# A change to a kernel

A Trainium2 kernel in Tile for eight cores. Each change is traced through the code before it is run; then its result is given, and at the end why.

## The inputs

From the reference program:

~~~python
kernel_name = 'mk_decoder_preln_d1_seqx_r4_4657a9'
~~~

The reference program's inputs, by name, type and shape, before any split over the cores:

~~~text
x: bfloat16 [8, 256, 512]
ctx_2048: bfloat16 [8, 256, 512]
L0_attn_in_proj_w: bfloat16 [10272, 512]
L0_attn_conv_w: bfloat16 [6144, 1, 4]
L0_attn_conv_b: bfloat16 [6144]
L0_attn_dt_bias: bfloat16 [32]
L0_attn_A_log: bfloat16 [32]
L0_attn_D: bfloat16 [32]
L0_attn_norm_w: bfloat16 [4096]
L0_attn_out_proj_w: bfloat16 [512, 4096]
L0_ffn_gate_up_proj: bfloat16 [4, 512, 1024]
L0_ffn_down_proj: bfloat16 [4, 512, 512]
~~~

## The kernel

This version passes the check below.

~~~python
import numpy as np
from contextlib import ExitStack
import concourse.bass as bass
import concourse.tile as tile
from concourse import mybir
from concourse.libnrt import ArmIdentity, logical_to_physical_core_id
from concourse.replica_groups import get_dma_mask_from_physical
ALL = ("core_a", "core_b", "hbm")
F32 = mybir.dt.float32
BF = mybir.dt.bfloat16
ACT = mybir.ActivationFunctionType
OP = mybir.AluOpType
AX = mybir.AxisListType
def input_shard_spec():
    return {"x": (ALL, None, None), "ctx_2048": (ALL, None, None)}
def _consts():
    ident = np.eye(128, dtype=np.float32)
    U = np.triu(np.ones((128, 128), np.float32))
    am = np.zeros((128, 128), np.float32)
    bm = np.zeros((128, 128), np.float32)
    for k in range(32):
        for i in range(4):
            am[96 + k, 4 * k + i] = 2.0 ** (30 * i)
            bm[96 + k, 4 * k + i] = -(2.0 ** (-14 - 30 * i))
        bm[96 + k, : 4 * k] = -(2.0**20)
    P = np.zeros((128, 128), np.float32)
    for tok in range(128):
        P[tok, (tok % 4) * 32 + tok // 4] = 1
    sel = np.zeros((128, 32), np.float32)
    for k in range(96):
        sel[k, k % 32] = 1
    bo = np.kron(np.eye(4), np.ones((32, 32))).astype(np.float32)
    mm = np.zeros((128, 4, 4), np.float32)
    for i in range(80):
        if i % 64 < 16:
            mm[i, (i % 64) // 4, i % 4] = 1
    return np.concatenate([ident, U, np.ones((128, 128), np.float32), bm, P, sel, bo, mm.reshape(128, 16), am], 1)
def kernel(tc, ins, outs):
    nc = tc.nc
    out = outs[0]
    x, ctx = ins["x"], ins["ctx_2048"]
    w_in, conv_w, conv_b = ins["L0_attn_in_proj_w"], ins["L0_attn_conv_w"], ins["L0_attn_conv_b"]
    w_out = ins["L0_attn_out_proj_w"]
    gup, dwn = ins["L0_ffn_gate_up_proj"], ins["L0_ffn_down_proj"]
    cnp = _consts()
    CW = cnp.shape[1]
    cd = nc.inline_tensor(cnp.astype(mybir.dt.np(BF)), name="kconst")
    V, S, G, T = nc.vector, nc.scalar, nc.gpsimd, nc.tensor
    with ExitStack() as st:
        cp = st.enter_context(tc.sbuf_pool(name="const", bufs=1))
        ps = st.enter_context(tc.psum_pool(name="ps", bufs=1))
        def bank(tag, bufs, shape, dt=F32, name=None):
            return ps.tile(shape, dt, name=name or tag, tag=tag, bufs=bufs)
        ET = mybir.EngineType
        st.enter_context(tc.manual_schedule(engines={ET.SP, ET.PE, ET.DVE, ET.Activation, ET.Pool}))
        def load_w(r0, R):
            w = wp.tile([128, 4, R], BF, name="w%d" % R, tag="w%d" % R, bufs=(1 if R == 32 else NW))
            nc.sync.dma_start_transpose(out=w[:], in_=w_in[r0 : r0 + R, :])
            return w
        NW = 8
        x_sb = cp.tile([128, 2, 512], BF, name="x_sb")
        S.dma_start(out=x_sb[:], in_=x[0].rearrange("(t p) e -> p t e", p=128))
        cst = cp.tile([128, CW], BF, name="cst")
        S.dma_start(out=cst[:], in_=cd[:, :])
        prm = cp.tile([48, 768], BF, name="prm")
        G.memset(prm[:, 640:768], 0.0)
        rows = cp.tile([128, 96], BF, name="rows")
        ctx_sb = cp.tile([128, 2, 512], BF, name="ctx_sb")
        cz = cp.tile([128, 8, 512], BF, name="cz")
        G.memset(cz[:], 0.0)
        wk = st.enter_context(tc.sbuf_pool(name="wk", bufs=1))
        wp = st.enter_context(tc.sbuf_pool(name="wst", bufs=1))
        wdt = load_w(10240, 32)
        nc.sync.dma_start(out=prm[:, 0:512], in_=conv_w.rearrange("(j p) o k -> j (p o k)", p=128))
        nc.sync.dma_start(out=prm[:, 512:640], in_=conv_b.rearrange("(j p) -> j p", p=128))
        nc.sync.dma_start(out=prm[0:32, 640:768], in_=ins["L0_attn_norm_w"].rearrange("(j p) -> j p", p=128))
        wbc = [load_w(8192, 512)]
        for i, n in enumerate(["L0_attn_dt_bias", "L0_attn_A_log", "L0_attn_D"]):
            nc.sync.dma_start(out=rows[:, 32 * i : 32 * i + 32], in_=ins[n][:].partition_broadcast(128))
        wbc += [load_w(8192 + 512 * i, 512) for i in range(1, 4)]
        wX, wZ, Wo = [], [], []
        for i in range(8):
            wX.append(load_w(4096 + 512 * i, 512))
            wZ.append(load_w(512 * i, 512))
            if i in (0, 2, 4, 7):
                j = min(i // 2, 3)
                wo = wp.tile([128, 8, 512], BF, name="wo", tag="wo", bufs=3)
                Wo.append(wo)
                nc.sync.dma_start_transpose(out=wo[:], in_=w_out[:, 1024 * j : 1024 * j + 1024])
            if i == 1:
                nc.sync.dma_start(out=ctx_sb[:], in_=ctx[0].rearrange("(t p) e -> p t e", p=128))
                for j in range(4):
                    nc.sync.dma_start(out=cz[32 * j : 32 * j + 32].rearrange("p (t j) e -> p t j e", t=2)[:, :, j, :],
                                      in_=ctx[0].rearrange("(t j p) e -> j p t e", t=2, j=4)[j])
        gu, dn = [], []
        for hf in range(2):
            for e in range(4):
                w = wp.tile([128, 4, 512], BF, name="wgu", tag="w512", bufs=NW)
                nc.sync.dma_start(out=w[:], in_=gup[e].rearrange("(k p) f -> p k f", p=128)[:, :, 512 * hf : 512 * hf + 512])
                gu.append(w)
        for q in range(2):
            w = wp.tile([128, 8, 512], BF, name="wo", tag="wo", bufs=3)
            for e in range(2):
                nc.sync.dma_start(out=w[:, 4 * e : 4 * e + 4, :], in_=dwn[2 * q + e].rearrange("(k p) f -> p k f", p=128))
                dn.append(w[:, 4 * e : 4 * e + 4, :])
        ident = cst[:, 0:128]
        Ub = cst[:, 128:384]
        ones_bf = cst[:, 256:384]
        bmask = cst[:, 384:512]
        perm = cst[:, 512:640]
        sel = cst[:, 640:672]
        bones = cst[:, 672:800]
        mm = cst[:, 800:816].rearrange("p (j m) -> p j m", j=4)
        amask = cst[:, 816:944]
        S.preload_act_table_set("natural_log_exp_and_others")
        mhalf = cp.tile([128, 2], F32, name="mhalf")
        V.memset(mhalf[:], -0.5)
        wmt = cp.tile([128, 512], BF, name="wmt")
        V.memset(wmt[:], 0.001)
        xnT = cp.tile([128, 4, 256], BF, name="xnT")
        prT = cp.tile([128, 6, 48], F32, name="prT")
        ndt = cp.tile([128, 2, 32], F32, name="ndt")
        c96 = cp.tile([128, 384], BF, name="c96")
        selm = cp.tile([128, 32, 128], BF, name="selm")
        ctxT = cp.tile([128, 4, 8, 33], BF, name="ctxT")
        mxr = cp.tile([128, 16], BF, name="mxr")
        neg = cp.tile([16, 128], BF, name="neg")
        kmx = cp.tile([128, 2], F32, name="kmx")
        P = [cp.tile([128, 4, 512], BF, name="P%d" % i) for i in range(2)]
        rf = cp.tile([128, 96], F32, name="rf")
        x1 = [cp.tile([128, 512], F32, name="x1_%d" % t) for t in range(2)]
        x2 = [cp.tile([128, 512], F32, name="x2_%d" % t) for t in range(2)]
        qn = [cp.tile([128, 512], BF, name="qn%d" % t) for t in range(2)]
        flag = cp.tile([1, 2], mybir.dt.int32, name="flag")
        GE = (ET.PE, ET.DVE, ET.Activation)
        SC = float(1.0 / np.sqrt(np.float32(32.0)))
        pa = st.enter_context(tc.sbuf_pool(name="pa", bufs=1))
        BC = pa.tile([128, 16, 256], BF, name="BC")
        CBm = pa.tile([128, 8, 384], BF, name="CBm")
        def stats(src, mv, sp):
            stt = sp.tile([128, 6], F32, name="lnst", tag="lnst", bufs=2)
            V.bn_stats(stt[:], src)
            V.bn_aggr(mv, stt[:])
        def rsq(var, n, mul, eps, sp):
            tmp = sp.tile([128, n], F32, name="rst%d" % n, tag="rst%d" % n, bufs=2)
            rs = sp.tile([128, n], F32, name="rsv%d" % n, tag="rsv%d" % n, bufs=2)
            V.tensor_scalar(tmp[:], var, mul, eps, OP.mult, OP.add)
            G.tensor_tensor(rs[:], tmp[:], mhalf[:, 0:n], OP.pow)
            return rs
        def warm(n):
            d = bank("a", 3, [128, 512], name="warm")
            for _ in range(n):
                T.matmul(d[:], wmt[:, 0:128], wmt[:], start=True, stop=True)
        zps = []
        for i in range(4):
            zp = pa.tile([128, 2, 260], BF, name="zp%d" % i)
            G.memset(zp[:, :, 0:4], 0.0)
            zps.append(zp)
        xn = pa.tile([128, 2, 512], BF, name="xn")
        mv = pa.tile([128, 2, 2], F32, name="l1mv")
        for t in range(2):
            stats(x_sb[:, t, :], mv[:, t, :], pa)
        rs = rsq(mv[:, :, 1], 2, 1.0, 1e-5, pa)
        warm(6)
        Uf = pa.tile([128, 256], F32, name="Uf")
        V.tensor_copy(Uf[:], Ub)
        for t in range(2):
            V.tensor_scalar(xn[:, t, :], x_sb[:, t, :], mv[:, t, 0:1], rs[:, t : t + 1], OP.subtract, OP.mult)
        tpp = bank("b", 3, [128, 6, 48], BF)
        for k in range(4):
            T.transpose(tpp[:, k, :], prm[:, 0:512].rearrange("j (p k) -> j p k", k=4)[:, :, k], ident[0:48, 0:48])
        T.transpose(tpp[:, 4, :], prm[:, 512:640], ident[0:48, 0:48])
        T.transpose(tpp[:, 5, :], prm[:, 640:768], ident[0:48, 0:48])
        warm(5)
        for t in range(2):
            tp = bank("c", 2, [128, 4, 128], BF)
            for k in range(4):
                T.transpose(tp[:, k, :], xn[:, t, 128 * k : 128 * k + 128], ident)
            if t == 0:
                V.tensor_copy(xnT[:, :, 0:128], tp[:])
            else:
                V.tensor_copy(xnT[:, :, 128:256], tp[:])
        V.tensor_copy(prT[:], tpp[:])
        V.tensor_copy(rf[:], rows[:])
        f = lambda n, sh: pa.tile(sh, F32, name=n, bufs=1)
        eA = f("eA", [128, 32])
        S.activation(eA[:], rf[:, 32:64], ACT.Exp)
        def diag(blk, n):
            dg = pa.tile([128, n, 128], BF, name="dg", tag="dg%d" % n, bufs=4)
            G.affine_select(out=dg[:], in_=prT[:, 0:n, blk : blk + 1].to_broadcast([128, n, 128]),
                            compare_op=OP.is_equal, fill=0.0, base=0, pattern=[[0, n], [-1, 128]], channel_multiplier=1)
            return dg
        def mk_DI(g):
            d = pa.tile([128, 4, 128], BF, name="DIg", tag="DIg", bufs=L + 1)
            for i in range(4):
                h = 4 * g + i
                G.affine_select(out=d[:, i, :], in_=rf[:, 64 + h : 65 + h].to_broadcast([128, 128]),
                                compare_op=OP.is_equal, fill=0.0, base=0, pattern=[[-1, 128]], channel_multiplier=1)
            return d
        def mk_sel(q):
            G.tensor_copy(selm[0:96, 8 * q : 8 * q + 8], sel[0:96, 8 * q : 8 * q + 8, None].to_broadcast([96, 8, 128]))
            G.tensor_copy(selm[96:128, 8 * q : 8 * q + 8], amask[96:128, None, :].to_broadcast([32, 8, 128]))
        dps = bank("c", 2, [128, 2, 32])
        for t in range(2):
            for k in range(4):
                T.matmul(dps[:, t, :], xnT[:, k, 128 * t : 128 * t + 128], wdt[:, k, :], start=(k == 0), stop=(k == 3))
        v = f("v", [128, 2, 32])
        V.tensor_tensor(v[:], dps[:], rf[:, None, 0:32].to_broadcast([128, 2, 32]), OP.add)
        av_ = f("av", [128, 2, 32])
        V.scalar_tensor_tensor(av_[:], v[:], -1.0, v[:], OP.mult, OP.max)
        ev = f("ev", [128, 2, 32])
        S.activation(ev[:], av_[:], ACT.Exp, scale=-1.0)
        lg = f("lg1", [128, 2, 32])
        S.activation(lg[:], ev[:], ACT.Ln, bias=1.0)
        dt_f = f("dtf", [128, 2, 32])
        V.scalar_tensor_tensor(dt_f[:], v[:], 0.0, lg[:], OP.max, OP.add)
        dcl = f("dcl", [128, 2, 32])
        V.tensor_scalar(dcl[:], dt_f[:], 1e-37, None, OP.max)
        ldt = f("ldt", [128, 2, 32])
        S.activation(ldt[:], dcl[:], ACT.Ln)
        a3 = f("a3", [128, 2, 3, 32])
        for t in range(2):
            V.scalar_tensor_tensor(a3[:, t], dt_f[:, t : t + 1, :].to_broadcast([128, 3, 32]), -1.0,
                                   eA[:, None, :].to_broadcast([128, 3, 32]), OP.mult, OP.mult)
        def cums():
            cc = bank("c", 2, [128, 2, 32])
            T.matmul(cc[:, 0, :], Uf[:, 0:128], a3[:, 0, 0, :], start=True, stop=True)
            T.matmul(cc[:, 1, :], Uf[:, 0:128], a3[:, 1, 0, :], start=True, stop=False)
            T.matmul(cc[:, 1, :], Uf[:, 128:256], a3[:, 0, 0, :], start=False, stop=True)
            cr = bank("c", 2, [96, 256])
            a3m = a3[:].rearrange("p t r h -> p t (r h)")
            T.matmul(cr[:], a3m[:, 0, :], Uf[:], start=True, stop=False)
            T.matmul(cr[:, 128:256], a3m[:, 1, :], Uf[:, 0:128], start=False, stop=True)
            V.tensor_tensor(ndt[:], ldt[:], cc[:], OP.subtract)
            H = pa.tile([96, 256], BF, name="cH", bufs=1)
            V.tensor_copy(H[:], cr[:])
            R1 = pa.tile([96, 256], F32, name="cR1", bufs=1)
            V.tensor_tensor(R1[:], cr[:], H[:], OP.subtract)
            V.tensor_copy(c96[0:32, 0:256], H[0:32, :])
            M1 = pa.tile([96, 256], BF, name="cM1", bufs=1)
            V.tensor_copy(M1[:], R1[:])
            V.tensor_tensor(R1[:], R1[:], M1[:], OP.subtract)
            V.tensor_copy(c96[32:64, 0:256], M1[32:64, :])
            V.tensor_copy(c96[64:96, 0:256], R1[64:96, :])
            V.tensor_copy(c96[0:96, 256:384], c96[0:96, 128:256])
        L = 3
        zi = [0]
        def proj(w, pr):
            p = bank("a", 3, [128, 2, 256])
            for b in range(2):
                c0 = (2 * pr + b) * 128
                for k in range(4):
                    T.matmul(p[:, b, :], w[:, k, c0 : c0 + 128], xnT[:, k, :], start=(k == 0), stop=(k == 3))
            return p
        def zpad(p):
            zp = zps[zi[0] % 4]
            zi[0] += 1
            S.copy(zp[:, :, 4:260], p[:])
            return zp
        def dconv(zp, blk0):
            acc = pa.tile([128, 2, 256], BF, name="cacc", tag="cacc", bufs=2)
            for b in range(2):
                blk = blk0 + b
                V.tensor_scalar(acc[:, b, :], zp[:, b, 4:260], prT[:, 3, blk : blk + 1], prT[:, 4, blk : blk + 1], OP.mult, OP.add)
            for k in (2, 1, 0):
                for b in range(2):
                    blk = blk0 + b
                    V.scalar_tensor_tensor(acc[:, b, :], zp[:, b, k + 1 : k + 257], prT[:, k, blk : blk + 1], acc[:, b, :], OP.mult, OP.add)
            return acc
        def bc_pe(i, zp, dgs):
            cv = bank("b", 3, [128, 2, 256])
            for b in range(2):
                for k in range(4):
                    T.matmul(cv[:, b, :], dgs[b][:, k, :], zp[:, b, k + 1 : k + 257], start=(k == 0), stop=(k == 3))
            return cv
        def bc_pe_silu(i, cv):
            for b in range(2):
                blk = 2 * i + b
                S.activation(BC[:, blk, :], cv[:, b, :], ACT.Silu, bias=prT[:, 4, 32 + blk : 33 + blk])
        def x_pe(zp, dgs):
            cv = bank("b", 3, [128, 2, 2, 128], name="xcv")
            for b in range(2):
                for t in range(2):
                    for k in range(4):
                        T.matmul(cv[:, t, b, :], zp[:, b, 128 * t + k + 1 : 128 * t + k + 129], dgs[b][:, k, :], start=(k == 0), stop=False)
                    T.matmul(cv[:, t, b, :], ones_bf, dgs[b][:, 4, :], start=False, stop=True)
            return cv
        def x_tr(acc):
            cv = bank("b", 3, [128, 2, 2, 128], BF, name="xtr")
            for b in range(2):
                for t in range(2):
                    T.transpose(cv[:, t, b, :], acc[:, b, 128 * t : 128 * t + 128], ident)
            return cv
        Xs, zs, Ds, Es, ys, hs = {}, {}, {}, {}, {}, {}
        def bc_exp(g, t):
            h0 = 4 * g
            E = Es[g, t] = pa.tile([128, 4, 128 + 128 * t], BF, name="E%d" % t, tag="E%d" % t, bufs=2 + t)
            if t == 0:
                bc = bank("a", 3, [128, 4, 128])
                for i in range(4):
                    T.matmul(bc[:, i, :], selm[:, h0 + i, :], c96[:, 0:128], start=True, stop=True)
                for i in range(4):
                    S.activation(E[:, i, :], bc[:, i, :], ACT.Exp, bias=ndt[:, 0, h0 + i : h0 + i + 1])
                return
            for j in range(2):
                bc = bank("a", 3, [128, 2, 256])
                for i in range(2):
                    T.matmul(bc[:, i, :], selm[:, h0 + 2 * j + i, :], c96[:, 128:384], start=True, stop=True)
                for i in range(2):
                    h = h0 + 2 * j + i
                    for s in range(2):
                        S.activation(E[:, 2 * j + i, 128 * s : 128 * s + 128], bc[:, i, 128 * s : 128 * s + 128], ACT.Exp, bias=ndt[:, s, h : h + 1])
        def emul(g, t):
            E, g0 = Es[g, t], 4 * (g % 2)
            if t == 0:
                V.tensor_tensor(E[:], E[:], CBm[:, g0 : g0 + 4, 0:128], OP.mult)
                V.tensor_tensor(E[:], E[:], Ds[g][:], OP.add)
                return
            for j in range(2):
                V.tensor_tensor(E[:, 2 * j : 2 * j + 2, :], E[:, 2 * j : 2 * j + 2, :], CBm[:, g0 + 2 * j : g0 + 2 * j + 2, 128:384], OP.mult)
            V.tensor_tensor(E[:, :, 128:256], E[:, :, 128:256], Ds[g][:], OP.add)
        def y_mm(g, t):
            E = Es.pop((g, t))
            y = ys[g, t] = bank("b", 3, [128, 4, 128], name="y")
            for i in range(4):
                for s in range(t + 1):
                    T.matmul(y[:, i, :], Xs[g][:, s, i, :], E[:, i, 128 * s : 128 * s + 128], start=(s == 0), stop=(s == t))
        def gate(g, t, eng=None):
            hT = pa.tile([128, 4, 128], BF, name="hT", tag="hT", bufs=4)
            V.tensor_tensor(hT[:], ys.pop((g, t))[:], zs[g][:, :, 128 * t : 128 * t + 128], OP.mult)
            h2 = pa.tile([128, 4, 128], BF, name="h2", tag="h2", bufs=2)
            (eng or G).tensor_tensor(h2[:], hT[:], hT[:], OP.mult)
            hs[g, t] = (hT, h2)
        def outp(g, t, tag="c"):
            op = bank(tag, 2 if tag == "c" else 3, [128, 512], name="op")
            for i in range(4):
                T.matmul(op[:], hs[g, t][0][:, i, :], Wo[g // 2][:, (4 * g + i) % 8, :], start=(i == 0), stop=(i == 3))
            return op
        def sumsq(l):
            ss = bank("b", 3, [128, len(l)], name="ss")
            for n, (g, t) in enumerate(l):
                h2 = hs.pop((g, t))[1]
                for i in range(4):
                    T.matmul(ss[:, n : n + 1], h2[:, i, :], ones_bf[:, 0:1], start=(i == 0), stop=(i == 3))
            return rsq(ss[:], len(l), 1.0 / 512, 1e-6, pa)
        def acc_x1(g, t, op, rs):
            V.scalar_tensor_tensor(x1[t][:], op[:], rs, x_sb[:, t, :] if g == 0 else x1[t][:], OP.mult, OP.add)
        def cb_mm(g):
            cb = bank("c", 2, [128, 384], name="cb")
            T.matmul(cb[:, 0:256], BC[:, g, 0:128], BC[:, 8 + g, :], start=True, stop=True)
            T.matmul(cb[:, 256:384], BC[:, g, 128:256], BC[:, 8 + g, 128:256], start=True, stop=True)
            V.tensor_copy(CBm[:, g, :], cb[:])
        def mk_dgs(i):
            dgs[i] = [diag(32 + 2 * i, 4), diag(33 + 2 * i, 4)]
        DV = (1, 3)
        dgs, zp, cv = {}, {}, {}
        mk_dgs(0)
        mk_dgs(2)
        zp[0] = zpad(proj(wbc[0], 0))
        zp[1] = zpad(proj(wbc[0], 1))
        a1 = dconv(zp[1], 34)
        cums()
        zp[2] = zpad(proj(wbc[1], 0))
        cv[0] = bc_pe(0, zp[0], dgs[0])
        bc_pe_silu(0, cv[0])
        mk_dgs(4)
        zp[3] = zpad(proj(wbc[1], 1))
        S.activation(BC[:, 2:4, :], a1[:], ACT.Silu)
        cv[2] = bc_pe(2, zp[2], dgs[2])
        bc_pe_silu(2, cv[2])
        mk_dgs(5)
        a3_ = dconv(zp[3], 38)
        zp[4] = zpad(proj(wbc[2], 0))
        zp[5] = zpad(proj(wbc[2], 1))
        mk_dgs(6)
        cv[4] = bc_pe(4, zp[4], dgs[4])
        bc_pe_silu(4, cv[4])
        zp[6] = zpad(proj(wbc[3], 0))
        S.activation(BC[:, 6:8, :], a3_[:], ACT.Silu)
        cv[5] = bc_pe(5, zp[5], dgs[5])
        bc_pe_silu(5, cv[5])
        mk_dgs(7)
        zp[7] = zpad(proj(wbc[3], 1))
        cb_mm(0)
        cb_mm(1)
        cv[6] = bc_pe(6, zp[6], dgs[6])
        bc_pe_silu(6, cv[6])
        xd = {0: [diag(0, 5), diag(1, 5)]}
        G.memset(c96[96:128, 128:256], 0.0)
        G.tensor_copy(c96[96:128, 0:128], bmask[96:128, :])
        G.tensor_copy(c96[96:128, 256:384], bmask[96:128, :])
        mk_sel(0)
        z0 = zpad(proj(wX[0], 0))
        cb_mm(2)
        cb_mm(3)
        cv[7] = bc_pe(7, zp[7], dgs[7])
        bc_pe_silu(7, cv[7])
        k2s = {}
        def attn_ctx(t):
            tp = bank("b", 3, [128, 4, 128], BF)
            for k in range(4):
                T.transpose(tp[:, k, :], ctx_sb[:, t, 128 * k : 128 * k + 128], ident)
            V.tensor_copy(ctxT[:, :, 4 * t : 4 * t + 4, 0:32], tp[:].rearrange("p k (h c) -> p k h c", h=4))
            k2s[t] = pa.tile([128, 512], BF, name="k2", tag="k2", bufs=1)
            V.tensor_tensor(k2s[t][:], ctx_sb[:, t, :], ctx_sb[:, t, :], OP.mult)
        def attn_kb(t):
            kb = bank("b", 3, [128, 512], name="kb")
            T.matmul(kb[:], bones, k2s[t][:], start=True, stop=True)
            V.tensor_reduce(kmx[:, t : t + 1], kb[:], AX.X, OP.max)
        Ds[0] = mk_DI(0)
        for g in range(8):
            todo = [(g - lag, t) for t, lag in ((0, 1), (1, L)) if g - lag >= 0]
            Xs[g] = pa.tile([128, 2, 4, 128], BF, name="Xg", tag="Xg", bufs=L + 1)
            zs[g] = pa.tile([128, 4, 256], BF, name="zg", tag="zg", bufs=L + 1)
            if g > 0:
                z0 = zpad(proj(wX[g], 0))
            z1 = zpad(proj(wX[g], 1))
            if g == 0:
                cb_mm(4)
                cb_mm(5)
            acc = dconv(z1, 4 * g + 2)
            bc_exp(g, 0)
            if g + 1 - L >= 0:
                bc_exp(g + 1 - L, 1)
            for w in todo:
                y_mm(*w)
            cv0 = x_pe(z0, xd.pop(g))
            for w in todo:
                gate(*w)
            pz0 = proj(wZ[g], 0)
            S.activation(Xs[g][:, :, 0:2, :], cv0[:], ACT.Silu)
            S.activation(zs[g][:, 0:2, :], pz0[:], ACT.Silu)
            pz1 = proj(wZ[g], 1)
            S.activation(zs[g][:, 2:4, :], pz1[:], ACT.Silu)
            ops = []
            if todo:
                ops.append(outp(*todo[0]))
            cv1 = x_tr(acc)
            S.activation(Xs[g][:, :, 2:4, :], cv1[:], ACT.Silu)
            if len(todo) > 1:
                ops.append(outp(*todo[1]))
            emul(g, 0)
            if g == 0:
                cb_mm(6)
                cb_mm(7)
            if g + 1 - L >= 0:
                emul(g + 1 - L, 1)
            for j in range(4 * g, 4 * g + 4):
                V.tensor_scalar(Wo[j // 8][:, j % 8, :], Wo[j // 8][:, j % 8, :], prT[:, 5, j : j + 1], None, OP.mult)
            if todo:
                rs = sumsq(todo)
                if g == 7:
                    y_mm(7, 0)
                    gate(7, 0, V)
                for n, (gg, t) in enumerate(todo):
                    acc_x1(gg, t, ops[n], rs[:, n : n + 1])
            if g < 7:
                xd[g + 1] = [diag(4 * g + 4, 5), diag(4 * g + 5, 5)]
                Ds[g + 1] = mk_DI(g + 1)
            if g in (0, 2, 4):
                mk_sel(g // 2 + 1)
            if g == 1:
                V.memset(neg[:], -1.0)
                V.memset(ctxT[:, :, :, 32:33], 1.0)
            if g in (3, 5):
                attn_ctx((g - 3) // 2)
            if g in (4, 6):
                attn_kb((g - 4) // 2)
        TMAX = float(32.0 * 75.0 * 75.0)
        oks, ons, fst = {}, {}, {}
        def ln_a(src, key):
            m = wk.tile([128, 2], F32, name="lnmv", tag="lnmv", bufs=2)
            stats(src, m[:], wk)
            fst[key] = (m, rsq(m[:, 1:2], 1, 1.0, 1e-5, wk))
        def ln_b(src, dst, key):
            m, r = fst.pop(key)
            V.tensor_scalar(dst, src, m[:, 0:1], r[:], OP.subtract, OP.mult)
        def q_apply(t):
            ln_b(x1[t][:], qn[t][:], ("q", t))
            q2 = wk.tile([128, 512], BF, name="q2", tag="q2", bufs=1)
            V.tensor_tensor(q2[:], qn[t][:], qn[t][:], OP.mult)
            return q2
        def q_bound(t, q2):
            qb = bank("c", 2, [128, 512], name="qb")
            T.matmul(qb[:], bones, q2[:], start=True, stop=True)
            qmx = wk.tile([128, 1], F32, name="qmx", tag="qmx", bufs=2)
            V.tensor_reduce(qmx[:], qb[:], AX.X, OP.max)
            oks[t] = wk.tile([128, 1], BF, name="ok", tag="ok", bufs=2)
            V.tensor_scalar(oks[t][:], qmx[:], kmx[:, t : t + 1], TMAX, OP.mult, OP.is_le)
        def q_flag(t):
            fl = bank("c", 2, [1, 1], name="fl")
            T.matmul(fl[:], oks[t][:], ones_bf[:, 0:1], start=True, stop=True)
            V.tensor_copy(flag[:, t : t + 1], fl[:])
        def guard(t):
            v = nc.values_load(flag[0:1, t : t + 1], engines=GE, min_val=0, max_val=128)
            with tc.If(v < 128, preferred_fallthrough_block=False):
                mz = row_max(t)
                Pf = BC[:, 0:8].rearrange("p (n a) b -> p n (a b)", n=4)
                for j in range(4):
                    logits(t, j, Pf, mz)
                    av(t, j, Pf)
        def logits(t, j, Pj=None, mz=None):
            Pj = P[j % 2] if Pj is None else Pj
            for n in range(4):
                lt = bank("a", 3, [128, 512], name="lt")
                T.matmul(lt[:], cz[:, 4 * t + j, 128 * n : 128 * n + 128], qn[t][:], start=True, stop=mz is None)
                if mz is not None:
                    T.matmul(lt[:], neg[:], mz[:, j].rearrange("p a b -> p (a b)"), start=False, stop=True)
                S.activation(Pj[:, n, :], lt[:], ACT.Exp, scale=SC)
        def av(t, j, Pj=None):
            hh, Pj = 4 * t + j, P[j % 2] if Pj is None else Pj
            if t not in ons:
                ons[t] = wk.tile([128, 4, 4, 32], BF, name="on", tag="on", bufs=2)
            ov = bank("b", 3, [128, 4, 33], name="ov")
            for m in range(4):
                for n in range(4):
                    T.matmul(ov[:, m, :], Pj[:, n, 128 * m : 128 * m + 128], ctxT[:, n, hh, :], start=(n == 0), stop=(n == 3))
            rd = wk.tile([128, 4], F32, name="rd", tag="rd", bufs=2)
            V.reciprocal(rd[:], ov[:, :, 32])
            V.tensor_tensor(ons[t][:, :, j, :], ov[:, :, 0:32], rd[:, :, None].to_broadcast([128, 4, 32]), OP.mult)
        def fin(t):
            at = bank("b", 3, [128, 4, 128], name="at")
            for m in range(4):
                T.matmul(at[:, m, :], ons[t][:, m].rearrange("p j c -> p (j c)"), ident, start=True, stop=True)
            V.tensor_tensor(x2[t][:], at[:].rearrange("p a b -> p (a b)"), x1[t][:], OP.add)
        def row_max(t):
            for j in range(4):
                for m in range(4):
                    lg = bank("a", 3, [128, 512], name="lgf")
                    T.matmul(lg[:], qn[t][:, 128 * m : 128 * m + 128], cz[:, 4 * t + j, :], start=True, stop=True)
                    V.tensor_reduce(mxr[:, 4 * j + m : 4 * j + m + 1], lg[:], AX.X, OP.max)
            mT = bank("b", 3, [16, 128], BF, name="mT")
            T.transpose(mT[:], mxr[:], ident)
            mz = BC[0:16, 8:16].rearrange("p (j a) (b c) -> p j (a b) c", j=4, c=128)
            for j in range(4):
                V.tensor_tensor(mz[:, j], mT[:, None, :].to_broadcast([16, 4, 128]),
                                mm[0:16, j, :, None].to_broadcast([16, 4, 128]), OP.mult)
            return mz
        F = {}
        def f_x2b(t):
            F["x2b", t] = wk.tile([128, 512], BF, name="x2b", tag="x2b", bufs=2)
            G.tensor_copy(F["x2b", t][:], x2[t][:])
        def f_tr(t):
            tp = bank("b", 3, [128, 4, 128], BF, name="tpx")
            for k in range(4):
                T.transpose(tp[:, k, :], F["xf", t][:, 128 * k : 128 * k + 128], perm)
            F["xfT", t] = wk.tile([128, 4, 128], BF, name="xfT", tag="xfT", bufs=2)
            V.tensor_copy(F["xfT", t][:], tp[:])
        def f_xf(t):
            F["xf", t] = wk.tile([128, 512], BF, name="xf", tag="xf", bufs=2)
            ln_b(x2[t][:], F["xf", t][:], ("f", t))
        def f_gu(t, hf):
            pg = F["pg", t, hf] = bank("c", 2, [128, 2, 256], name="pg")
            for u in range(2):
                for k in range(4):
                    for e in range(4):
                        T.matmul(pg[32 * e : 32 * e + 32, u, :], F["xfT", t][:, k, 32 * e : 32 * e + 32],
                                 gu[4 * u + e][:, k, 256 * hf : 256 * hf + 256],
                                 start=(k == 0), stop=(k == 3), tile_position=(0, 32 * e))
            th = F["th", t, hf] = wk.tile([128, 256], F32, name="th", tag="th", bufs=2)
            S.activation(th[:], pg[:, 0, :], ACT.Tanh, scale=0.5)
        def f_act(t, hf):
            th, pg = F["th", t, hf], F["pg", t, hf]
            V.scalar_tensor_tensor(th[:], th[:], 1.0, pg[:, 0, :], OP.add, OP.mult)
            it = F["it", t, hf] = wk.tile([128, 256], BF, name="it", tag="it", bufs=2)
            V.scalar_tensor_tensor(it[:], th[:], 0.5, pg[:, 1, :], OP.mult, OP.mult)
        def f_tr2(t, hf):
            tp = bank("b", 3, [128, 2, 128], BF, name="tpi")
            for k in range(2):
                T.transpose(tp[:, k, :], F["it", t, hf][:, 128 * k : 128 * k + 128], ident)
            F["iT", t, hf] = wk.tile([128, 2, 128], BF, name="iT", tag="iT", bufs=2)
            V.tensor_copy(F["iT", t, hf][:], tp[:])
        def f_dn(t, hf):
            if hf == 0:
                F["o", t] = bank("b", 3, [128, 512], name="o")
                T.matmul(F["o", t][:], perm, F["x2b", t][:], start=True, stop=False, skip_group_check=True)
            o = F["o", t]
            for k in range(2):
                for e in range(4):
                    T.matmul(o[32 * e : 32 * e + 32, :], F["iT", t, hf][:, k, 32 * e : 32 * e + 32], dn[e][:, 2 * hf + k, :],
                             start=False, stop=(hf == 1 and k == 1), skip_group_check=True, tile_position=(0, 32 * e))
            if hf == 1 and t == 0:
                S.copy(mine[0][:], o[:])
            elif hf == 1:
                V.tensor_copy(mine[1][:, 0:256], o[:, 0:256])
                S.copy(mine[1][:, 256:512], o[:, 256:512])
        mine = [wk.tile([128, 512], BF, name="mine%d" % t) for t in range(2)]
        eb = [None, wk.tile([128, 8, 512], BF, name="eb1")]
        def gather(t):
            for arm in tc.SwitchCoreId(engines=[ET.Pool, ET.SP, ET.Activation], n=128):
                rank = arm.logical % 8
                base = arm.logical - rank
                dst = logical_to_physical_core_id(base, arm.node_id_4)
                to = ArmIdentity(dst, n=128).pa
                c.remote_dma(eb[t][:, rank, :], mine[t][:], remote_sem=c.sems[t], pid=to.pnc, routing_id=to.rid,
                             dma_engine_mask=get_dma_mask_from_physical(arm.pa.phys, to.phys))
                if rank == 0:
                    total = sum(bin(get_dma_mask_from_physical(logical_to_physical_core_id(base + r, arm.node_id_4), dst)).count("1")
                                for r in range(8))
                    c.wait_inc(c.sems[t], total, acquire=[eb[t][:]])
                    for e in range(4):
                        eng = nc.sync if t == 0 or e % 2 == 0 else nc.scalar
                        eng.dma_start(out=out.rearrange("r (t g e) h -> t e g r h", t=2, e=4)[t, e],
                                      in_=eb[t][32 * e : 32 * e + 32, :, :])
        def op1(g, t):
            op = outp(g, t)
            rs = sumsq([(g, t)])
            acc_x1(g, t, op, rs[:])
        bc_exp(6, 1)
        y_mm(5, 1)
        op70 = outp(7, 0, "a")
        rs70 = sumsq([(7, 0)])
        gate(5, 1, V)
        acc_x1(7, 0, op70, rs70[:])
        ln_a(x1[0][:], ("q", 0))
        emul(6, 1)
        op51 = outp(5, 1)
        rs51 = sumsq([(5, 1)])
        bc_exp(7, 1)
        q2 = q_apply(0)
        acc_x1(5, 1, op51, rs51[:])
        y_mm(6, 1)
        logits(0, 0)
        gate(6, 1, V)
        emul(7, 1)
        op61 = outp(6, 1)
        rs61 = sumsq([(6, 1)])
        logits(0, 1)
        y_mm(7, 1)
        gate(7, 1, V)
        acc_x1(6, 1, op61, rs61[:])
        op71 = outp(7, 1)
        rs71 = sumsq([(7, 1)])
        av(0, 0)
        logits(0, 2)
        acc_x1(7, 1, op71, rs71[:])
        ln_a(x1[1][:], ("q", 1))
        q_bound(0, q2)
        av(0, 1)
        logits(0, 3)
        q2 = q_apply(1)
        q_flag(0)
        av(0, 2)
        logits(1, 0)
        q_bound(1, q2)
        av(0, 3)
        logits(1, 1)
        guard(0)
        fin(0)
        ln_a(x2[0][:], ("f", 0))
        f_x2b(0)
        q_flag(1)
        av(1, 0)
        f_xf(0)
        logits(1, 2)
        f_tr(0)
        av(1, 1)
        f_gu(0, 0)
        logits(1, 3)
        f_act(0, 0)
        f_gu(0, 1)
        av(1, 2)
        f_act(0, 1)
        guard(1)
        f_tr2(0, 0)
        f_tr2(0, 1)
        f_dn(0, 0)
        av(1, 3)
        eb[0] = wp.tile([128, 8, 512], BF, name="wo", tag="wo", bufs=3)
        c = st.enter_context(tc.collective(replica_groups=[list(range(8))], shared_outs=[eb[0][:], eb[1][:]], sems=2))
        fin(1)
        ln_a(x2[1][:], ("f", 1))
        f_dn(0, 1)
        f_x2b(1)
        f_xf(1)
        warm(4)
        f_tr(1)
        warm(2)
        gather(0)
        f_gu(1, 0)
        f_gu(1, 1)
        f_act(1, 0)
        f_tr2(1, 0)
        f_act(1, 1)
        f_dn(1, 0)
        warm(2)
        f_tr2(1, 1)
        f_dn(1, 1)
        gather(1)
~~~

## The check

Each version is built for the chip and then run in the instruction-level simulator with its race detector on. The run must end, and the outputs must be finite and agree with the reference within bounds. A version can fail by a data race, a semaphore race, a deadlock, NaN or inf, wrong values, a read of memory that it has not written, or a refusal by the build. The simulator fills memory that was never written with NaN and refuses most reads of bytes that still belong to an earlier tile. Tile gives a tile its slot at its first write; tiles of one tag take their slots in the order in which the code first writes them, while other ready work may be reordered; a deadlock over slots is found when the kernel is built.

## Change 1, to the kernel above

~~~diff
--- before.py
+++ after.py
@@ -115,6 +115,7 @@
         S.preload_act_table_set("natural_log_exp_and_others")
         mhalf = cp.tile([128, 2], F32, name="mhalf")
         V.memset(mhalf[:], -0.5)
+        idf = cp.tile([128, 2, 128], F32, name="idf")
         wmt = cp.tile([128, 512], BF, name="wmt")
         V.memset(wmt[:], 0.001)
         xnT = cp.tile([128, 4, 256], BF, name="xnT")
@@ -129,7 +130,6 @@
         P = [cp.tile([128, 4, 512], BF, name="P%d" % i) for i in range(2)]
         rf = cp.tile([128, 96], F32, name="rf")
         x1 = [cp.tile([128, 512], F32, name="x1_%d" % t) for t in range(2)]
-        x2 = [cp.tile([128, 512], F32, name="x2_%d" % t) for t in range(2)]
         qn = [cp.tile([128, 512], BF, name="qn%d" % t) for t in range(2)]
         flag = cp.tile([1, 2], mybir.dt.int32, name="flag")
         GE = (ET.PE, ET.DVE, ET.Activation)
@@ -310,14 +310,14 @@
                     h = h0 + 2 * j + i
                     for s in range(2):
                         S.activation(E[:, 2 * j + i, 128 * s : 128 * s + 128], bc[:, i, 128 * s : 128 * s + 128], ACT.Exp, bias=ndt[:, s, h : h + 1])
-        def emul(g, t):
+        def emul(g, t, eng=None):
             E, g0 = Es[g, t], 4 * (g % 2)
             if t == 0:
                 V.tensor_tensor(E[:], E[:], CBm[:, g0 : g0 + 4, 0:128], OP.mult)
                 V.tensor_tensor(E[:], E[:], Ds[g][:], OP.add)
                 return
             for j in range(2):
-                V.tensor_tensor(E[:, 2 * j : 2 * j + 2, :], E[:, 2 * j : 2 * j + 2, :], CBm[:, g0 + 2 * j : g0 + 2 * j + 2, 128:384], OP.mult)
+                (eng if j and eng else V).tensor_tensor(E[:, 2 * j : 2 * j + 2, :], E[:, 2 * j : 2 * j + 2, :], CBm[:, g0 + 2 * j : g0 + 2 * j + 2, 128:384], OP.mult)
             V.tensor_tensor(E[:, :, 128:256], E[:, :, 128:256], Ds[g][:], OP.add)
         def y_mm(g, t):
             E = Es.pop((g, t))
@@ -451,7 +451,11 @@
                 rs = sumsq(todo)
                 if g == 7:
                     y_mm(7, 0)
+                    bc_exp(6, 1)
                     gate(7, 0, V)
+                    y_mm(5, 1)
+                    op70 = outp(7, 0, "a")
+                    gate(5, 1, V)
                 for n, (gg, t) in enumerate(todo):
                     acc_x1(gg, t, ops[n], rs[:, n : n + 1])
             if g < 7:
@@ -461,6 +465,8 @@
                 mk_sel(g // 2 + 1)
             if g == 1:
                 V.memset(neg[:], -1.0)
+                G.tensor_copy(idf[:, 0], ident)
+                G.tensor_copy(idf[:, 1], perm)
                 V.memset(ctxT[:, :, :, 32:33], 1.0)
             if g in (3, 5):
                 attn_ctx((g - 3) // 2)
@@ -497,11 +503,11 @@
                 mz = row_max(t)
                 Pf = BC[:, 0:8].rearrange("p (n a) b -> p n (a b)", n=4)
                 for j in range(4):
-                    logits(t, j, Pf, mz)
+                    logits(t, j, None, Pf, mz)
                     av(t, j, Pf)
-        def logits(t, j, Pj=None, mz=None):
+        def logits(t, j, ns=None, Pj=None, mz=None):
             Pj = P[j % 2] if Pj is None else Pj
-            for n in range(4):
+            for n in range(4) if ns is None else ns:
                 lt = bank("a", 3, [128, 512], name="lt")
                 T.matmul(lt[:], cz[:, 4 * t + j, 128 * n : 128 * n + 128], qn[t][:], start=True, stop=mz is None)
                 if mz is not None:
@@ -518,11 +524,14 @@
             rd = wk.tile([128, 4], F32, name="rd", tag="rd", bufs=2)
             V.reciprocal(rd[:], ov[:, :, 32])
             V.tensor_tensor(ons[t][:, :, j, :], ov[:, :, 0:32], rd[:, :, None].to_broadcast([128, 4, 32]), OP.mult)
-        def fin(t):
-            at = bank("b", 3, [128, 4, 128], name="at")
+        def fin_a(t):
+            F["at", t] = bank("b", 3, [128, 4, 128], name="at")
+            T.matmul(F["at", t][:].rearrange("p a b -> p (a b)"), idf[:, 0], x1[t][:], start=True, stop=False, skip_group_check=True)
+        def fin_b(t):
+            at = F["at", t]
             for m in range(4):
-                T.matmul(at[:, m, :], ons[t][:, m].rearrange("p j c -> p (j c)"), ident, start=True, stop=True)
-            V.tensor_tensor(x2[t][:], at[:].rearrange("p a b -> p (a b)"), x1[t][:], OP.add)
+                T.matmul(at[:, m, :], ons[t][:, m].rearrange("p j c -> p (j c)"), ident, start=False, stop=True, skip_group_check=True)
+            F["x2", t] = at[:].rearrange("p a b -> p (a b)")
         def row_max(t):
             for j in range(4):
                 for m in range(4):
@@ -537,18 +546,27 @@
                                 mm[0:16, j, :, None].to_broadcast([16, 4, 128]), OP.mult)
             return mz
         F = {}
+        def f_ln(t):
+            m = wk.tile([128, 2], F32, name="lnmv", tag="lnmv", bufs=2)
+            stats(F["x2", t], m[:], wk)
+            F["xf", t] = wk.tile([128, 512], BF, name="xf", tag="xf", bufs=2)
+            V.tensor_scalar(F["xf", t][:], F["x2", t], m[:, 0:1], None, OP.subtract)
+            F["rs", t] = rsq(m[:, 1:2], 1, 1.0, 1e-5, wk)
         def f_x2b(t):
             F["x2b", t] = wk.tile([128, 512], BF, name="x2b", tag="x2b", bufs=2)
-            G.tensor_copy(F["x2b", t][:], x2[t][:])
+            S.copy(F["x2b", t][:], F["x2", t])
         def f_tr(t):
             tp = bank("b", 3, [128, 4, 128], BF, name="tpx")
             for k in range(4):
                 T.transpose(tp[:, k, :], F["xf", t][:, 128 * k : 128 * k + 128], perm)
             F["xfT", t] = wk.tile([128, 4, 128], BF, name="xfT", tag="xfT", bufs=2)
             V.tensor_copy(F["xfT", t][:], tp[:])
-        def f_xf(t):
-            F["xf", t] = wk.tile([128, 512], BF, name="xf", tag="xf", bufs=2)
-            ln_b(x2[t][:], F["xf", t][:], ("f", t))
+        def f_rs(t):
+            rp = bank("b", 3, [128, 1], name="rp")
+            T.matmul(rp[:], idf[:, 1], F["rs", t][:], start=True, stop=True)
+            rr = F["rr", t] = wk.tile([128, 2], F32, name="rr", tag="rr", bufs=2)
+            V.tensor_scalar(rr[:, 0:1], rp[:], 0.5, None, OP.mult)
+            V.scalar_tensor_tensor(rr[:, 1:2], rr[:, 0:1], 2.0, rr[:, 0:1], OP.mult, OP.mult)
         def f_gu(t, hf):
             pg = F["pg", t, hf] = bank("c", 2, [128, 2, 256], name="pg")
             for u in range(2):
@@ -558,18 +576,18 @@
                                  gu[4 * u + e][:, k, 256 * hf : 256 * hf + 256],
                                  start=(k == 0), stop=(k == 3), tile_position=(0, 32 * e))
             th = F["th", t, hf] = wk.tile([128, 256], F32, name="th", tag="th", bufs=2)
-            S.activation(th[:], pg[:, 0, :], ACT.Tanh, scale=0.5)
+            S.activation(th[:], pg[:, 0, :], ACT.Tanh, scale=F["rr", t][:, 0:1])
         def f_act(t, hf):
             th, pg = F["th", t, hf], F["pg", t, hf]
             V.scalar_tensor_tensor(th[:], th[:], 1.0, pg[:, 0, :], OP.add, OP.mult)
             it = F["it", t, hf] = wk.tile([128, 256], BF, name="it", tag="it", bufs=2)
-            V.scalar_tensor_tensor(it[:], th[:], 0.5, pg[:, 1, :], OP.mult, OP.mult)
+            V.scalar_tensor_tensor(it[:], th[:], F["rr", t][:, 1:2], pg[:, 1, :], OP.mult, OP.mult)
         def f_tr2(t, hf):
             tp = bank("b", 3, [128, 2, 128], BF, name="tpi")
             for k in range(2):
                 T.transpose(tp[:, k, :], F["it", t, hf][:, 128 * k : 128 * k + 128], ident)
             F["iT", t, hf] = wk.tile([128, 2, 128], BF, name="iT", tag="iT", bufs=2)
-            V.tensor_copy(F["iT", t, hf][:], tp[:])
+            (S.copy if t == 1 else V.tensor_copy)(F["iT", t, hf][:], tp[:])
         def f_dn(t, hf):
             if hf == 0:
                 F["o", t] = bank("b", 3, [128, 512], name="o")
@@ -585,55 +603,56 @@
                 V.tensor_copy(mine[1][:, 0:256], o[:, 0:256])
                 S.copy(mine[1][:, 256:512], o[:, 256:512])
         mine = [wk.tile([128, 512], BF, name="mine%d" % t) for t in range(2)]
-        eb = [None, wk.tile([128, 8, 512], BF, name="eb1")]
+        GR = [[(0, 1, 2, 4, 3, 5, 6, 7)], [(0, 1), (2, 4), (5, 6), (3, 7)]]
+        eb = [[None], [wk.tile([128, len(l), 512], BF, name="eb1%d" % i) for i, l in enumerate(GR[1])]]
         def gather(t):
+            s0 = len(GR[0]) * t
             for arm in tc.SwitchCoreId(engines=[ET.Pool, ET.SP, ET.Activation], n=128):
                 rank = arm.logical % 8
                 base = arm.logical - rank
                 dst = logical_to_physical_core_id(base, arm.node_id_4)
                 to = ArmIdentity(dst, n=128).pa
-                c.remote_dma(eb[t][:, rank, :], mine[t][:], remote_sem=c.sems[t], pid=to.pnc, routing_id=to.rid,
-                             dma_engine_mask=get_dma_mask_from_physical(arm.pa.phys, to.phys))
+                mask = lambda r: get_dma_mask_from_physical(logical_to_physical_core_id(base + r, arm.node_id_4), dst)
+                i = [rank in l for l in GR[t]].index(True)
+                c.remote_dma(eb[t][i][:, GR[t][i].index(rank), :], mine[t][:], remote_sem=c.sems[s0 + i], pid=to.pnc, routing_id=to.rid,
+                             dma_engine_mask=mask(rank))
                 if rank == 0:
-                    total = sum(bin(get_dma_mask_from_physical(logical_to_physical_core_id(base + r, arm.node_id_4), dst)).count("1")
-                                for r in range(8))
-                    c.wait_inc(c.sems[t], total, acquire=[eb[t][:]])
-                    for e in range(4):
-                        eng = nc.sync if t == 0 or e % 2 == 0 else nc.scalar
-                        eng.dma_start(out=out.rearrange("r (t g e) h -> t e g r h", t=2, e=4)[t, e],
-                                      in_=eb[t][32 * e : 32 * e + 32, :, :])
+                    for i, l in enumerate(GR[t]):
+                        c.wait_inc(c.sems[s0 + i], sum(bin(mask(r)).count("1") for r in l), acquire=[eb[t][i][:]])
+                        for n, r in enumerate(l):
+                            eng = nc.sync if t == 0 or n % 2 == 0 else nc.scalar
+                            eng.dma_start(out=out[r, 128 * t : 128 * t + 128].rearrange("(g e) h -> e g h", e=4), in_=eb[t][i][:, n, :])
         def op1(g, t):
             op = outp(g, t)
             rs = sumsq([(g, t)])
             acc_x1(g, t, op, rs[:])
-        bc_exp(6, 1)
-        y_mm(5, 1)
-        op70 = outp(7, 0, "a")
         rs70 = sumsq([(7, 0)])
-        gate(5, 1, V)
+        op51 = outp(5, 1)
         acc_x1(7, 0, op70, rs70[:])
         ln_a(x1[0][:], ("q", 0))
-        emul(6, 1)
-        op51 = outp(5, 1)
+        emul(6, 1, G)
         rs51 = sumsq([(5, 1)])
         bc_exp(7, 1)
+        y_mm(6, 1)
         q2 = q_apply(0)
+        gate(6, 1, V)
         acc_x1(5, 1, op51, rs51[:])
-        y_mm(6, 1)
-        logits(0, 0)
-        gate(6, 1, V)
-        emul(7, 1)
+        emul(7, 1, G)
+        logits(0, 0, (0, 1, 2))
         op61 = outp(6, 1)
         rs61 = sumsq([(6, 1)])
-        logits(0, 1)
+        logits(0, 0, (3,))
+        logits(0, 1, (0, 1))
         y_mm(7, 1)
         gate(7, 1, V)
         acc_x1(6, 1, op61, rs61[:])
+        logits(0, 1, (2, 3))
+        av(0, 0)
+        logits(0, 2, (0,))
         op71 = outp(7, 1)
         rs71 = sumsq([(7, 1)])
-        av(0, 0)
-        logits(0, 2)
         acc_x1(7, 1, op71, rs71[:])
+        logits(0, 2, (1, 2, 3))
         ln_a(x1[1][:], ("q", 1))
         q_bound(0, q2)
         av(0, 1)
@@ -645,45 +664,44 @@
         q_bound(1, q2)
         av(0, 3)
         logits(1, 1)
+        q_flag(1)
         guard(0)
-        fin(0)
-        ln_a(x2[0][:], ("f", 0))
+        fin_a(0)
+        fin_b(0)
+        av(1, 0)
+        f_ln(0)
         f_x2b(0)
-        q_flag(1)
-        av(1, 0)
-        f_xf(0)
         logits(1, 2)
+        av(1, 1)
+        logits(1, 3)
         f_tr(0)
-        av(1, 1)
+        f_rs(0)
         f_gu(0, 0)
-        logits(1, 3)
+        av(1, 2)
         f_act(0, 0)
         f_gu(0, 1)
-        av(1, 2)
+        guard(1)
+        fin_a(1)
+        av(1, 3)
         f_act(0, 1)
-        guard(1)
+        fin_b(1)
+        f_ln(1)
+        f_x2b(1)
         f_tr2(0, 0)
+        f_dn(0, 0)
+        f_tr(1)
         f_tr2(0, 1)
-        f_dn(0, 0)
-        av(1, 3)
-        eb[0] = wp.tile([128, 8, 512], BF, name="wo", tag="wo", bufs=3)
-        c = st.enter_context(tc.collective(replica_groups=[list(range(8))], shared_outs=[eb[0][:], eb[1][:]], sems=2))
-        fin(1)
-        ln_a(x2[1][:], ("f", 1))
+        eb[0] = [wp.tile([128, 8, 512], BF, name="wo", tag="wo", bufs=3)]
+        c = st.enter_context(tc.collective(replica_groups=[list(range(8))], shared_outs=[e[:] for l in eb for e in l], sems=5))
+        f_rs(1)
+        f_gu(1, 0)
         f_dn(0, 1)
-        f_x2b(1)
-        f_xf(1)
-        warm(4)
-        f_tr(1)
-        warm(2)
+        f_gu(1, 1)
         gather(0)
-        f_gu(1, 0)
-        f_gu(1, 1)
         f_act(1, 0)
         f_tr2(1, 0)
         f_act(1, 1)
         f_dn(1, 0)
-        warm(2)
         f_tr2(1, 1)
         f_dn(1, 1)
         gather(1)
~~~

### Trace

1. The hunks in order.
 - `idf` is a new `[128, 2, 128]` F32 tile in `cp`, and `x2` is removed.
 - `emul` takes an engine for the j=1 product.
 - The g=7 iteration now contains `bc_exp(6, 1)`, `y_mm(5, 1)`, `op70` and `gate(5, 1, V)`. The g=1 iteration fills `idf` on Pool.
 - `logits` gains `ns`. `fin` becomes `fin_a`/`fin_b`, with the residual added in PSUM tag "b".
 - `f_ln`, `f_x2b`, `f_rs`, `f_gu` and `f_act` move the LayerNorm scale behind the gate/up product. `f_tr2(1)` copies on ScalarE.
 - `eb[1]` becomes four tiles, with five semaphores and new output DMAs. The tail order changes.

2. Who writes `idf`, and when? `G.tensor_copy(idf[:, 0], ident)` and the `perm` copy run at g=1. The first reader is `fin_a(0)`, long after the loop. Both copies are SBUF to SBUF, so they are legal on GpSimd. `cp` gains 1024 bytes per partition and loses 4096.

3. Does `emul(6, 1, G)` race with VectorE? Pool multiplies E[:, 2:4, :] while VectorE multiplies E[:, 0:2, :]. The following VectorE add covers all four heads in columns 128:256, and it is a tracked read-after-write on the tile. All operands are in SBUF. Tile emits the semaphore, so this closes.

4. Buffers around g=7. `todo` is (6,0),(4,1).
 - `E1` has three slots. E(4,1) was popped at the iteration's start, so (5,1) and (6,1) fit. E(7,1) comes after `y_mm(5, 1)`. `emul(5,1)` precedes that y product in the same iteration.
 - `h2` has two slots. The todo pair is consumed by `sumsq(todo)`, then (7,0) and (5,1) fill both. `rs70` and `rs51` read them before `gate(6, 1, V)` needs one.
 - Tag "c" holds the two `ops` until `acc_x1`. `op70` uses "a", and `op51` is issued after the two `acc_x1`. `op70` is released before `bc_exp(7, 1)`.
 - The x1[1] order stays 4,5,6,7, and x1[0] ends with 6,7.

5. Split `logits`. For (0,0): n = 0,1,2 and then 3, all into P[0]. For (0,1): 0,1 and then 2,3 into P[1]. `logits(0, 2, (0,))` rewrites P[0] after `av(0, 0)`. `logits(1,2)` follows `av(1,0)`, and `logits(1,3)` follows `av(1,1)`. Each n is covered once. In `guard`, `logits(t, j, None, Pf, mz)` matches the new signature. `av(1, 3)` was already issued after `guard(1)` before the change, so the relative order is kept.

6. `fin_a`/`fin_b` and the written-bits. `fin_a(0)` writes 512 fp32 columns with `start=True`, which is one full bank over four quadrants: the bits are cleared and then set in every column. `fin_b` issues m = 0,1,2,3 with `start=False`, each adding onto 128 columns. For t=1, `av(1, 3)` comes between them, but its "ov" tile is another bank. Its start flags cannot clear at1, since the Trainium skill's PSUM page confines the clear to the written bank. The result is x1 plus attention, tokens on partitions, as the old add gave. The fp32 product with an identity follows the same operand style as `Uf` with `a3`.

7. PSUM readers of `F["x2", t]`. `bn_stats` and `tensor_scalar` each have one PSUM tensor input, and ScalarE copies the same bank. Could VectorE and ScalarE collide there? They are on one tensor, and the bank tracker orders same-bank accesses of two engines.

8. Algebra of the delayed scale. xf = x − mean. `rp` = perm^T·rs, so row (tok%4)*32+tok//4 receives rs[tok], the same order as `xfT`. rr0 = 0.5·rs and rr1 = 2·rr0² = 0.5·rs². Tanh receives 0.5·rs·g. The product is (1+tanh)·g·0.5·rs²·u, where g and u each lack one rs, which equals silu(rs·g)·(rs·u). Both scalars are `[128,1]` F32 in SBUF and written before use.

9. Tag "b", three slots, at the tail. First writes run: at1, ov13, tpi00, o0, tpx1, tpi01, rp1. o0 stays live until `f_dn(0, 1)`, which is issued after rp1. Can rp1 get a slot? Live at that point are o0, plus tpx1 and tpi01, each released by a VectorE copy already issued ahead of `f_rs(1)`. Slots come from the pool of free ones, so rp1 takes tpx1's slot once `F["xfT", 1]` is copied. A strict rotation would point rp1 at o0 and block, but the allocator is described as a free pool. at1 is read by `f_ln(1)` and `f_x2b(1)` before tpx1 is needed. Later, o1 and tpi11 are only two.

10. Tag "c" at the tail: pg00, pg01, pg10, pg11. `f_act(0,0)` and `f_act(0,1)` both precede `f_gu(1, 0)`, so two slots suffice. `th`, `it`, `iT`, `xfT` and `rr` each have at most two live. iT00 is freed by `f_dn(0,0)`, and iT01 by `f_dn(0,1)` before `f_tr2(1,1)`.

11. `eb[0]` takes a "wo" slot. Wo0 to Wo3 and two dn tiles precede it, and Wo3's last reader is `outp(7, 1)`, well before. The dn tiles keep the other two slots for `f_dn(1,1)`.

12. Gather. GR[0] is one group with s0=0. GR[1] has four groups with s0=1, so semaphores 1..4, five in all. Rank 0 gives i=0, index 0; rank 4 gives i=1, index 1; rank 7 gives i=3, index 1. All ranks 0..7 appear once. Each wait totals the mask bits of exactly the ranks that increment that semaphore. Can a pair's early completions satisfy it? Only the full sum passes, so neither sender can be missing. `mask(rank)` is the old mask written from logical ids. Each tile is acquired before its DMAs.

13. Output DMAs. The destination is `out[r, ...]` viewed as [4, 32, 512], and the source is [128, 512]. Elements walk e, g, h against partition 32e+g, so row 4g+e receives the right token, and the sizes both equal 65536. Is the unequal rank refused? The DMA page of the Trainium skill chooses k from both sides' outer dims separately, here 4 and 128, and reports copies whose sides are split differently. Nothing printed demands equal ranks, though a builder check on shape stays a small risk. The partition side steps only through dim 0.

14. Weighing: the riskiest new access is rp1 in tag "b" while o0 is open. The copy into `F["xfT", 1]`, issued ahead of `f_rs(1)`, closes it. The DMA with unequal ranks is second. No certain fault was met, so the forecast is a pass.

Verdict before the run: it passes the check (chance of passing: 77 in 100).

### Result

The version passed the check.

## Why change 1 passed

A near version deadlocked:

~~~text
concourse.bass_interp.DeadlockException: Deadlock detected!
Tile mT_2222 (needed by I-2173, BassTileConditionalBlock from kernel.py::502) is waiting for a slot of tag 'b' of pool 'ps' (bufs=3); only 1 of that tag's slots is held (by at_2124), but this control-flow block can't start until as many are free as its body uses.
If the tiles on a line above must be live at the same time, raise bufs= for their tag or give some of them another tag.
Core 0, ins I-2372, InstMatmult from kernel.py::533 deadlocked waiting for instruction I-2371, InstTensorTensor from kernel.py::526 to complete in instruction I-2372
[cut]
~~~

From that version to this one:

~~~diff
--- before.py
+++ after.py
@@ -663,9 +663,9 @@
         logits(1, 0)
         q_bound(1, q2)
-        fin_a(0)
         av(0, 3)
         logits(1, 1)
         q_flag(1)
         guard(0)
+        fin_a(0)
         fin_b(0)
         av(1, 0)
~~~

The easiest place to break is the split of `fin` around `guard`. `fin_a` opens an `at` tile of PSUM tag "b" (`bufs=3`) and `fin_b` is still to write it. The `tc.If` in `guard` takes tag "b" itself: `mT` in `row_max`, then an `ov` in each of four `av` calls.

The rule comes from the message: the control-flow block "can't start until as many are free as its body uses". An `at` left open across the block is released only after `fin_b`, which is traced behind the block, so the wait closes a cycle.

The near version had `fin_a(0)` ahead of `av(0, 3)` and `guard(0)`. Its message names `mT_2222` waiting on tag 'b' with one slot held, by `at_2124`. Here `guard(0)` comes first, then `fin_a(0)` and `fin_b(0)`.

The second block is kept the same way: `guard(1)` precedes `fin_a(1)`. Before it, `at` of t=0 has had its last readers issued in `f_ln(0)` and `f_x2b(0)`, the `tpx` and `rp` tiles have been copied out, and `o` is first written in `f_dn(0, 0)`, after the block. So no tag "b" tile has to stay live across either `If`.

On a chip. No chip run of this version is shown, and a pass in the simulator leaves that open.

The trace in hindsight. The pass was reached without the deciding check. Step 5 met `guard` only for the signature of `logits` and for the order of `av(1, 3)`, and steps 6 and 9 followed the `at` tiles without asking whether one is open when the `If` starts. Step 14 ranked `rp1` as the riskiest access, a different slot question. 

The recounts hold: 1024 bytes gained against 4096 lost, five semaphores, 65536 elements on both sides, and the tag "b" order `at1`, `ov13`, `tpi00`, `o0`, `tpx1`, `tpi01`, `rp1`. The result settles two doubts for the build and simulator: `rp1` gets a slot while `o0` is open, and the DMA with sides of unequal rank is accepted. Step 9 rested on the free-pool description of the allocator.

To carry over. When a change splits a PSUM accumulation into an opening and a closing part near a `tc.If`, list the tiles of each tag that are live across the block and compare them with the slots its body uses.
